# A change to a kernel

A Trainium2 kernel in raw Bass. Each change is traced through the code before it is run; then its result is given, and at the end why.

## The inputs

From the reference program:

~~~python
kernel_name = 'mk_adj_preln_d1_adj_r2_fe6a57'
_drawn_inputs = setup_inputs
def setup_inputs(seed: int=0):
    np.random.seed(seed)
    _w = jnp.asarray
    def _rec_inputs():
        import jax
        import jax.numpy as jnp
        _gk = jax.random.key(seed)
        x = -1.003e-05 + 0.01 * jax.random.normal(jax.random.fold_in(_gk, 1), (8192, 128), jnp.float32)
        _w = (1.0 + jnp.arange(8192, dtype=jnp.float32)) ** (-0.5)
        _w = _w / _w.mean()
        _pij = jnp.clip(0.00195312 * _w[:, None] * _w[None, :], 0.0, 1.0)
        _a = jax.random.uniform(jax.random.fold_in(_gk, 2), (8192, 8192)) < _pij
        adj = _a.astype(jnp.int32)
        return (x, adj)
    x, adj = _rec_inputs()
    def _L0_gnn_setup():
        import jax, jax.numpy as jnp
        import numpy as np
        EPS = 1e-07
        MAX_NORM = 1.0 - 0.001
        ALPHA = 0.2
        NEG_INF = -9000000000000000.0
        def _proj(x, max_norm=MAX_NORM):
            norm = jnp.clip(jnp.linalg.norm(x, axis=-1, keepdims=True), EPS)
            return jnp.where(norm > max_norm, x / norm * max_norm, x)
        def _logmap0(x):
            norm = jnp.clip(jnp.linalg.norm(x, axis=-1, keepdims=True), EPS, 1.0 - EPS)
            return jnp.arctanh(norm) * x / norm
        def _expmap0(v):
            norm = jnp.clip(jnp.linalg.norm(v, axis=-1, keepdims=True), EPS)
            return jnp.tanh(norm) * v / norm
        key = jax.random.key(seed)
        k1, k2, k3 = jax.random.split(key, 3)
        N, D = (6144, 128)
        x = jax.random.normal(k1, (N, D), dtype=jnp.float32) * 0.01
        adj = jax.random.randint(k2, (N, N), 0, 2, dtype=jnp.int32)
        a = jax.random.normal(k3, (2 * D, 1), dtype=jnp.float32) * 0.2
        a = _proj(a, 0.9)
        return {'x': x, 'adj': adj, 'a': a}
    _L0_gnn_all = _L0_gnn_setup()
    _L0_gnn_in = {k: v for k, v in _L0_gnn_all.items() if k in ('a',)}
    del _L0_gnn_all
    return {'x': x, 'adj': adj, 'L0_gnn_a': _L0_gnn_in['a']}
def setup_inputs(seed=0):
    import zlib
    import numpy as np
    out = dict(_drawn_inputs(seed))
    spreads = {}
    factors = {}
    for name, (base, spread) in spreads.items():
        noise = np.random.default_rng([zlib.crc32(name.encode()), seed]).standard_normal(out[name].shape)
        drawn = base * np.exp(spread * noise) if base else spread * noise
        out[name] = jnp.asarray(drawn.astype(out[name].dtype))
    for name, factor in factors.items():
        out[name] = (out[name] * factor).astype(out[name].dtype)
    return out
~~~

## The kernel

This version passes the check below. Parts that the changes do not touch are left out, as marked.

~~~python
from contextlib import ExitStack
import concourse.bass as bass
from concourse import mybir
ALU = mybir.AluOpType
ACT = mybir.ActivationFunctionType
AX_X = mybir.AxisListType.X
F32 = mybir.dt.float32
BF16 = mybir.dt.bfloat16
I32 = mybir.dt.int32
RMAX = bass.bass_isa.ReduceOp.max
P = 128
def gat_kernel(nc: bass.Bass, x: bass.AP, adj: bass.AP, att: bass.AP, out: bass.AP,
               a8_dram: bass.AP, brow_dram: bass.AP):
    N, D = x.shape
    NT = N // P
    R = 4
    BLK = R * P
    NB = N // BLK
    QW = 2048
    NQ = N // QW
    SQ = QW // P
    ST = N // P
    DV = D + 1
    SLOPE = 0.2
    UP = 1.0 - SLOPE
    LN_EPS = 1e-5
    EPS = 1e-7
    NMAX = 1.0 - 2.0 ** -23
    MAX_NORM = 1.0 - 0.001
    BSC = 2.0 ** -24
    MARGIN = 80.0
    CH = 8
    NCH = NT // CH
    VD = 12
    LAG = 1
    QRING = 6
    D_OF_16 = (0, 3)
    T_OF_16 = (5, 8, 11, 13)
    V_OF_16 = D_OF_16 + T_OF_16
    TC = len(T_OF_16)
    MC = (SQ - TC) * P
    BANKS, LEAD, AHEAD = 5, 3, 4
    SQUARES_AT, TANH_AT, SCALED_AT = 9, 39, 44
    CONSTANTS = (0.5, 1.5)
    C_HALF, C_3HALF = range(2)
    ROOT_MAGIC = 0x5F3759DF
    TINY = 1e-30
    assert NB * BLK == N and D == P and SQ == 16 and ST == NQ * SQ
    with ExitStack() as ctx:
        def sb(name, shape, dt=F32):
            return ctx.enter_context(nc.sbuf_tensor(name, shape, dt))
        def psum(name, shape, dt=F32):
            return ctx.enter_context(nc.psum_tensor(name, shape, dt))
        def sem(name):
            return ctx.enter_context(nc.semaphore(name))
        s_sb = sb("s_sb", [P, QRING * R * QW], BF16)
        v = sb("v", [P, NT, DV])
        sc = sb("sc", [P, R * TC * P], BF16)
        mt = sb("mt", [P, 2, R * TC, P], BF16)
        brow = sb("brow", [P, N], BF16)
        junk = sb("junk", [P, QW], BF16)
# ... lines 62 to 65 left out
        flag = sb("flag", [P, 2, R])
        musum = sb("musum", [P, DV])
        ident = sb("ident", [P, P])
        identb = sb("identb", [P, P], BF16)
# ... lines 70 to 99 left out
        mu_ps = acc[:, 512:512 + DV]
# ... lines 101 to 105 left out
        mt_in = [sem(f"mt_in{i}") for i in range(2)]
# ... lines 107 to 121 left out
        v_act = sem("v_act")
        mu_ok = sem("mu_ok")
        mu_out = sem("mu_out")
        mx_ok = sem("mx_ok")
        mxg_ok = sem("mxg_ok")
# ... lines 127 to 132 left out
        a8_in = [sem(f"a8_in{p}") for p in range(2)]
        dve_c = sem("dve_c")
        pool_c = sem("pool_c")
        signs = sem("signs")
        signs_act = sem("signs_act")
        rowmax = sem("rowmax")
        diag_ok = sem("diag_ok")
        flag_ok = sem("flag_ok")
        bits_ok = sem("bits_ok")
        masked = sem("masked")
        t_ok = sem("t_ok")
        score_ok = sem("score_ok")
        summed = sem("summed")
        exp_ok = sem("exp_ok")
        pv_ok = sem("pv_ok")
        first_ok = sem("first_ok")
        acc_out = sem("acc_out")
        sq_ok = sem("sq_ok")
        seed_ok = sem("seed_ok")
# ... lines 152 to 161 left out
        x_view = x.rearrange("(t p) d -> p t d", p=P)
        block = ctx.enter_context(nc.Block())
        def mask_at(quarter, r, n=1):
            c = (quarter % QRING * R + r) * QW
            return s_sb[:, c:c + n * QW]
        def vd(t):
            return v[:, t, 0:D]
        def bank_of(b, pair):
            return (2 * b + pair) % 3 * 512
        def is_d(g):
            return g % 16 in D_OF_16
        def is_t(g):
            return g % 16 in T_OF_16
        def is_v(g):
            return g % 16 in V_OF_16
        def tile_of(g):
            k = g % 16
            if is_t(g):
                return SQ - TC + T_OF_16.index(k)
            return k - sum(t < k for t in T_OF_16)
        def col_of(g):
            return g % ST // SQ * SQ + tile_of(g)
        def upto(g, steps):
            return g // 16 * len(steps) + sum(k < g % 16 for k in steps)
        def d_upto(g):
            return upto(g, D_OF_16)
        def v_upto(g):
            return upto(g, V_OF_16)
        def v_at(n):
            return n // len(V_OF_16) * 16 + V_OF_16[n % len(V_OF_16)]
        def a_upto(g):
            return g - v_upto(g)
        def m_upto(g):
            return g - upto(g, T_OF_16)
        def bank(g):
            return mb[m_upto(g) % BANKS]
        def bank_before(g):
            n = m_upto(g) - BANKS
            per = 16 - TC
            return n // per * 16 + [k for k in range(16) if k not in T_OF_16][n % per]
        def wait_mask(engine, item):
            if item < R:
                engine.wait_ge(signs, item // 2 + 1)
            elif item < NQ * R:
                engine.wait_ge(signs_act, item - R + 1)
            else:
                engine.wait_ge(signs, (item - NQ * R) // 2 + 1 + R // 2)
        def wait_entries(engine, item):
            q = item // R
            engine.wait_ge(adj_in[item % (QRING * R)], 16 * (q // QRING + 1))
        @block.sync
        def _(sp):
            for c in range(NCH):
                sp.dma_start(v[:, c * CH:(c + 1) * CH, 0:D],
                             x_view[:, c * CH:(c + 1) * CH, :]).then_inc(x_in[c], 16)
                if c == 0:
                    for k in range(2):
                        sp.dma_start(avec[:, k:k + 1], att[k * P:(k + 1) * P, :]).then_inc(a_in, 16)
            sp.wait_ge(rows_sb, 1)
            sp.dma_start(a8_dram.rearrange("(t p) -> t p", p=P), tr_a[:, :]).then_inc(rows_out, 16)
            sp.wait_ge(rows_out, 16)
            sp.dma_start(a8row[:, 0:BLK], a8_dram[0:BLK].partition_broadcast(P)).then_inc(a8_in[0], 16)
            def scores(b):
                if b != 1:
                    sp.wait_ge(t_ok, v_upto((b - 1) * ST))
                    sp.wait_ge(score_ok, a_upto((b - 1) * ST))
                sp.dma_start(a8row[:, b % 2 * BLK:b % 2 * BLK + BLK],
                             a8_dram[b * BLK:b * BLK + BLK].partition_broadcast(P)).then_inc(a8_in[b % 2], 16)
            def rows(t, b):
                return t[b * BLK:b * BLK + BLK, :].rearrange("(r p) d -> p r d", p=P)
            def store(b):
                sp.wait_ge(ob_ok, 16 * (b + 1))
                sp.dma_start(rows(out, b), ob[:, :, :]).then_inc(out_ok, 16)
            def transpose(q):
                sp.wait_ge(scaled, q + 1)
                if q >= 2:
                    sp.wait_ge(t_ok, v_upto((q - 1) * SQ))
                sp.dma_start_transpose(mt[:, q % 2, :, :], sc[:, :]).then_inc(mt_in[q % 2], 16)
            scores(1)
            transpose(0)
            for b in range(NB):
                transpose(b * NQ + 1)
                if 0 < b < NB - 1:
                    scores(b + 1)
                transpose(b * NQ + 2)
                transpose(b * NQ + 3)
                if b > 0:
                    store(b - 1)
                if b + 1 < NB:
                    transpose(b * NQ + 4)
                else:
                    sp.dma_start(xb[:, :, :], rows(x, b)).then_inc(xb_in, 16)
            for pair in range(2):
                sp.wait_ge(last_ok, pair + 1)
                rows_of = slice((NB - 1) * BLK + 2 * pair * P, (NB - 1) * BLK + (2 * pair + 2) * P)
                sp.dma_start(out[rows_of, :].rearrange("(r p) d -> p r d", p=P), ob[:, 2 * pair:2 * pair + 2, :]
                             ).then_inc(out_ok, 16)
            sp.wait_ge(out_ok, 16 * (NB + 1))
        @block.gpsimd
        def _(pool):
            G = nc.gpsimd
            G.memset(ident[:, :], 0.0).then_inc(pool_c, 1)
            G.memset(ones[:, :], 1.0)
            G.memset(half[:, :], 0.5)
            pool.wait_ge(pool_c, 1)
            G.affine_select(out=ident[:, :], in_=ident[:, :], compare_op=ALU.not_equal, fill=1.0,
                            base=0, pattern=[[-1, P]], channel_multiplier=1).then_inc(pool_c, 1)
            pool.wait_ge(pool_c, 2)
            G.tensor_copy(identb[:, :], ident[:, :]).then_inc(consts, 1)
            G.memset(v[:, :, D:DV], 1.0).then_inc(v_ones, 1)
            for c, value in enumerate(CONSTANTS):
                last = G.memset(con[:, c, :], value)
            last.then_inc(pool_c, 1)
            pool.wait_ge(pool_c, 3)
            links = [3]
            def chain(ins):
                links[0] += 1
                ins.then_inc(pool_c, 1)
                pool.wait_ge(pool_c, links[0])
            def load(q):
                if q >= NB * NQ:
                    return
                b, k = q // NQ, q % NQ
                if q >= QRING:
                    pool.wait_ge(masked, d_upto((q - QRING + 1) * SQ))
                    pool.wait_ge(summed, a_upto((q - QRING + 1) * SQ))
                    pool.wait_ge(scaled, q - QRING + 1)
                for r in range(R):
                    G.dma_start(mask_at(q, r), adj[b * BLK + r * P:b * BLK + (r + 1) * P, k * QW:(k + 1) * QW]
                                ).then_inc(adj_in[(q * R + r) % (QRING * R)], 16)
            def root(done):
                y, w = fs[:, 4, :], fs[:, 3, :]
                pool.wait_ge(seed_ok, done)
                chain(G.tensor_tensor(fs[:, 1, :], fs[:, 2, :], con[:, C_HALF, :], ALU.mult))
                for k in range(3):
                    chain(G.tensor_tensor(w, y, y, ALU.mult))
                    chain(G.tensor_tensor(w, w, fs[:, 1, :], ALU.mult))
                    chain(G.tensor_tensor(w, con[:, C_3HALF, :], w, ALU.subtract))
                    chain(G.tensor_tensor(y, y, w, ALU.mult))
                G.tensor_tensor(fs[:, 5, :], fs[:, 2, :], y, ALU.mult).then_inc(root_ok, 1)
            def add_x(done):
                pool.wait_ge(ob_mul, R * done)
                G.dma_start(ob[:, :, :], x[(done - 1) * BLK:done * BLK, :].rearrange("(r p) d -> p r d", p=P),
                            accum_op=ALU.add).then_inc(ob_ok, 16)
            pool.wait_ge(x_in[4], 16)
            for q in range(NQ):
                load(q)
            pool.wait_ge(mx_ok, 1)
            G.partition_all_reduce(mxg[:, 0:3], mx[:, 0:3], P, RMAX).then_inc(mxg_ok, 1)
            pool.wait_ge(ab_ok, 1)
            for q in range(NQ, QRING):
                load(q)
            chain(G.tensor_tensor(fs[:, 1, :], con[:, C_HALF, :], con[:, C_HALF, :], ALU.mult))
            for b in range(NB):
                if b > 0:
                    load(b * NQ + 5)
                load(b * NQ + 6)
                if b > 0:
                    root(b)
                load(b * NQ + 7)
                if b > 0:
                    add_x(b)
                load(b * NQ + 8)
        @block.scalar
        def _(act):
            def sign(item):
                wait_entries(act, item)
                of = mask_at(item // R, item % R)
                nc.scalar.activation(of, of, ACT.Sign).then_inc(signs_act, 1)
            def score(g):
                b, j = g // ST, col_of(g)
                act.wait_ge(a8_in[b % 2], b // 2 * 16 + 16)
                if m_upto(g) < BANKS:
                    act.wait_ge(bits_ok, 1)
                elif is_d(bank_before(g)):
                    act.wait_ge(t_ok, v_upto(bank_before(g) + 1))
                else:
                    act.wait_ge(exp_ok, bank_before(g) + 1)
                nc.scalar.activation(bank(g)[:, :], a8row[:, b % 2 * BLK:b % 2 * BLK + BLK], ACT.Relu,
                                     bias=rbias[:, j:j + 1]).then_inc(score_ok, 1)
            def exp_step(g):
                j = col_of(g)
                if is_v(g):
                    act.wait_ge(t_ok, v_upto(g + 1))
                    source, offset = t_sb[:, v_upto(g) % 3, :], bias[:, j:j + 1]
                else:
                    act.wait_ge(summed, a_upto(g + 1))
                    source, offset = bank(g)[:, :], pbias[:, j:j + 1]
                if g >= 4:
                    act.wait_ge(pv_ok, g - 3)
                nc.scalar.activation(p_sb[:, g % 4, :], source, ACT.Exp, bias=offset).then_inc(exp_ok, 1)
            def square(done, r):
                act.wait_ge(acc_out, 2 * done)
                nc.scalar.activation(sq[:, r, :], acc_sb[:, r, 0:D], ACT.Square, accum_out=fs[:, 11, r:r + 1]
                                     ).then_inc(sq_ok, 1)
            def scaled_sum(done, r):
                act.wait_ge(gain_ok, done)
                if done > 1:
                    act.wait_ge(out_ok, 16 * (done - 1))
                nc.scalar.activation(ob[:, r, :], acc_sb[:, r, 0:D], ACT.Copy, scale=fs[:, 10, r:r + 1]
                                     ).then_inc(ob_mul, 1)
            def tanh(done):
                act.wait_ge(tanh_in, done)
                nc.scalar.activation(fs[:, 7, :], fs[:, 6, :], ACT.Tanh).then_inc(tanh_ok, 1)
            def act_block(b):
                for j in range(ST):
                    g = b * ST + j
                    if b > 0 and SQUARES_AT <= j < SQUARES_AT + R:
                        square(b, j - SQUARES_AT)
                    if b > 0 and j == TANH_AT:
                        tanh(b)
                    if b > 0 and SCALED_AT <= j < SCALED_AT + R:
                        scaled_sum(b, j - SCALED_AT)
                    exp_step(g)
                    if g + AHEAD < NB * ST and not is_v(g + AHEAD):
                        score(g + AHEAD)
            act.wait_ge(consts, 1)
            nc.scalar.activation(glob[:, 5:6], half[:, 0:1], ACT.Sqrt).then_inc(sqrt_ok, 1)
            for c in range(NCH + 1):
                for t in range(c * CH, min((c + 1) * CH, NT)):
                    if t == c * CH:
                        act.wait_ge(mean_ok, c + 1)
                    if t % 4 != 3:
                        nc.scalar.activation(vd(t), vd(t), ACT.Relu, bias=st[:, 6, t:t + 1]).then_inc(relu_act, 1)
                if c == NCH - 1:
                    act.wait_ge(stats_ok, 1)
                    nc.scalar.activation(st[:, 4, :], st[:, 3, :], ACT.Sqrt).then_inc(sqrt_ok, 1)
                for g in range(max(c - 1, 0) * CH // 4, c * CH // 4):
                    act.wait_ge(ut_ps, g + 1)
                    nc.scalar.activation(u_t[:, g * 512:(g + 1) * 512], mb[g % 4][:, :], ACT.Copy
                                         ).then_inc(ut_sb, 1)
                    if g == NT // 4 - 4:
                        act.wait_ge(norm_ok, 1)
                        nc.scalar.activation(st[:, 8, :], st[:, 7, :], ACT.Sqrt).then_inc(sqrt_ok, 1)
                    if g == NT // 4 - 3:
                        act.wait_ge(log_in, 1)
                        nc.scalar.activation(st[:, 11, :], st[:, 10, :], ACT.Ln).then_inc(log_ok, 1)
                    if g >= 8:
                        sign(g - 4)
            act.wait_ge(rows_ps, 1)
            nc.scalar.activation(tr_a[:, :], tr_ps[0:NT, 0:P], ACT.Copy).then_inc(rows_sb, 1)
            for n in range(NT // 4):
                act.wait_ge(brow_ps, n + 1)
                nc.scalar.activation(brow[:, n * 4 * P:(n + 1) * 4 * P], mb[n % 4][:, :], ACT.Copy
                                     ).then_inc(brow_sb, 1)
                if n % 4 == 3:
                    sign(12 + n // 4)
            for t in range(VD, NT):
                nc.scalar.activation(vd(t), vd(t), ACT.Copy, scale=st[:, 13, t:t + 1]).then_inc(v_act, 1)
            for g in range(AHEAD):
                if not is_v(g):
                    score(g)
            for b in range(NB):
                act_block(b)
            tanh(NB)
        @block.vector
        def _(dve):
            links = [0]
            def link(ins):
                links[0] += 1
                ins.then_inc(dve_c, 1)
                dve.wait_ge(dve_c, links[0])
            V = nc.vector
            def make_mask(item):
                if item >= NB * NQ * R:
                    return
                wait_entries(dve, item)
                wait_entries(dve, item + 1)
                of = mask_at(item // R, item % R, 2)
                V.tensor_scalar(of, of, 1.0, None, ALU.min).then_inc(signs, 1)
# ... lines 432 to 513 left out
            def row_max(item, product=junk[:, :]):
                k, r = item // R % NQ, item % R
                V.tensor_tensor_reduce(product, mask_at(item // R, r), brow[:, k * QW:(k + 1) * QW], 1.0,
                                       -1.0, ALU.mult, ALU.max, pm[:, r, k:k + 1]).then_inc(rowmax, 1)
            def scale(q):
                if q >= NB * NQ:
                    return
                if q > 0:
                    dve.wait_ge(mt_in[(q - 1) % 2], 16 * ((q - 1) // 2 + 1))
                for r in range(R):
                    last = V.tensor_scalar(sc[:, r * TC * P:(r + 1) * TC * P], mask_at(q, r)[:, MC:QW],
                                           rs[:, 4, r:r + 1], None, ALU.mult)
                last.then_inc(scaled, 1)
            maxima = [NQ * R]
            def next_max(item):
                if item < NB * NQ * R:
                    wait_mask(dve, item)
                    dve.wait_ge(rowmax, maxima[0])
                    row_max(item)
                    maxima[0] += 1
            def after(n):
                dve.wait_ge(dve_c, n)
            def counted(ins):
                links[0] += 1
                ins.then_inc(dve_c, 1)
                return links[0]
            def row_stats(b, stage):
                if stage == 0:
                    dve.wait_ge(rowmax, maxima[0])
                    counted(V.tensor_reduce(rs[:, 0, :], pm[:, :, :], AX_X, ALU.max))
                if stage == 1:
                    after(links[0])
                    V.scalar_tensor_tensor(rs[:, 1, :], rs[:, 0, :], -1.0 / BSC, aoff[:, b * R:b * R + R],
                                           ALU.mult, ALU.add)
                    V.tensor_scalar(flag[:, b % 2, :], rs[:, 0, :], 0.0, None, ALU.is_le).then_inc(flag_ok, 1)
                    counted(V.tensor_scalar(rs[:, 2, :], rs[:, 0, :], -SLOPE / BSC, glob[:, 2:3],
                                            ALU.mult, ALU.add))
                if stage == 2:
                    after(links[0])
                    counted(V.tensor_tensor(rs[:, 4, :], rs[:, 1, :], rs[:, 2, :], ALU.min))
                if stage == 3:
                    if b > 1:
                        dve.wait_ge(masked, d_upto((b - 1) * ST))
                        dve.wait_ge(summed, a_upto((b - 1) * ST))
                    after(links[0])
                    for r in range(R):
                        c = b % 2 * BLK + r * P
                        last = V.tensor_scalar(diag[:, c:c + P], identb[:, :], rs[:, 4, r:r + 1], None, ALU.mult)
                    last.then_inc(diag_ok, 1)
            def step(g):
                b, j, n = g // ST, col_of(g), v_upto(g)
                scores, t = a8row[:, b % 2 * BLK:b % 2 * BLK + BLK], t_sb[:, n % 3, :]
                if n >= 3:
                    dve.wait_ge(exp_ok, v_at(n - 3) + 1)
                if is_d(g):
                    dve.wait_ge(masked, d_upto(g) + 1)
                    offsets = bank(g)[:, :]
                else:
                    q, c = g // SQ, T_OF_16.index(g % 16)
                    dve.wait_ge(mt_in[q % 2], 16 * (q // 2 + 1))
                    offsets = mt[:, q % 2, :, :].rearrange("p (r c) k -> p r c k", c=TC)[:, :, c, :]
                    scores, t = scores.rearrange("p (r k) -> p r k", k=P), t.rearrange("p (r k) -> p r k", k=P)
                V.scalar_tensor_tensor(t, scores, nb8[:, j:j + 1], offsets, ALU.max, ALU.add).then_inc(t_ok, 1)
            x2, y = fs[:, 2, :], fs[:, 4, :]
            def fin_sums(done, pair):
                if pair == 0:
                    dve.wait_ge(first_ok, done)
                    if 1 < done < NB:
                        dve.wait_ge(ob_mul, R * (done - 1))
                else:
                    dve.wait_ge(pv_ok, done * ST)
                for r in (2 * pair, 2 * pair + 1):
                    c = bank_of(done - 1, pair) + r % 2 * DV
                    last = V.scalar_tensor_tensor(acc_sb[:, r, :], musum[:, :], flag[:, (done - 1) % 2, r:r + 1],
                                                  acc[:, c:c + DV], ALU.mult, ALU.add)
                last.then_inc(acc_out, 1)
            def fin_den(done):
                dve.wait_ge(acc_out, 2 * done)
                counted(V.reciprocal(fs[:, 0, :], acc_sb[:, :, D]))
            def fin_squares(done, stage):
                if stage == 0:
                    dve.wait_ge(sq_ok, R * done)
                after(links[0])
                counted(V.tensor_tensor(fs[:, 11, :], fs[:, 11, :], fs[:, 0, :], ALU.mult))
            def fin_seed(done, stage):
                after(links[0])
                if stage == 0:
                    counted(V.tensor_scalar(x2, fs[:, 11, :], TINY, None, ALU.max))
                else:
                    V.tensor_scalar(y.bitcast(I32), x2.bitcast(I32), -0.5, float(ROOT_MAGIC),
                                    ALU.mult, ALU.add).then_inc(seed_ok, 1)
            def fin_norm(done):
                dve.wait_ge(root_ok, done)
                V.tensor_scalar(fs[:, 6, :], fs[:, 5, :], EPS, None, ALU.max).then_inc(tanh_in, 1)
                V.tensor_scalar(fs[:, 8, :], y, 1.0 / EPS, None, ALU.min).then_inc(inv_ok, 1)
            def fin_gain(done, stage):
                if stage == 0:
                    dve.wait_ge(tanh_ok, done)
                    dve.wait_ge(inv_ok, done)
                    counted(V.scalar_tensor_tensor(fs[:, 9, :], fs[:, 7, :], MAX_NORM, fs[:, 8, :], ALU.min,
                                                   ALU.mult))
                else:
                    after(links[0])
                    V.tensor_tensor(fs[:, 10, :], fs[:, 9, :], fs[:, 0, :], ALU.mult).then_inc(gain_ok, 1)
            def finish(b, k, slot):
                if (k, slot) == (0, 1):
                    fin_sums(b, 0)
                    fin_sums(b, 1)
                if (k, slot) == (0, 2):
                    fin_den(b)
                if (k, slot) in ((1, 0), (1, 1)):
                    fin_squares(b, slot)
                if (k, slot) in ((1, 2), (1, 3)):
                    fin_seed(b, slot - 2)
                if (k, slot) == (2, 2):
                    fin_norm(b)
                if (k, slot) in ((2, 4), (2, 5)):
                    fin_gain(b, slot - 4)
            def dve_block(b):
                dve.wait_ge(a8_in[b % 2], b // 2 * 16 + 16)
                for k in range(NQ):
                    item = (b + 1) * (NQ * R) + R * k
                    for slot in range(len(V_OF_16)):
                        step(b * ST + k * SQ + V_OF_16[slot])
                        if b > 0:
                            finish(b, k, slot)
                        if (b, k, slot) == (0, 0, 0):
                            dve.wait_ge(mu_ok, 1)
                            V.tensor_copy(musum[:, :], mu_ps).then_inc(mu_out, 1)
                            scale(0)
                        if slot == 0:
                            if (b, k) != (0, 0):
                                next_max(item + 1)
                            else:
                                make_mask(item)
                        if slot == 1:
                            make_mask(item + 2)
                            if b == 0 and k < 2:
                                next_max(NQ * R + k)
                        if slot == 2:
                            next_max(item + 2)
                        if slot == 3:
                            next_max(item + 3)
                        if slot == 4 and k < NQ - 1:
                            scale(b * NQ + k + 1)
                            make_mask(item + 4)
                        if slot == 4 and k == NQ - 1:
                            if b + 1 < NB:
                                row_stats(b + 1, 0)
                                row_stats(b + 1, 1)
                            make_mask(item + 4)
                            if b + 1 < NB:
                                row_stats(b + 1, 2)
                                row_stats(b + 1, 3)
                            scale(b * NQ + k + 1)
                        if slot == 5:
                            next_max(item + 4)
            for k in range(NQ):
                dve.wait_ge(brow_sb, 4 * (k + 1))
                for r in range(R):
                    wait_mask(dve, R * k + r)
                    if R * k + r >= 2:
                        dve.wait_ge(rowmax, R * k + r - 1)
                    row_max(R * k + r, (junk[:, :], junk_p)[r % 2])
            dve.wait_ge(consts, 1)
            for stage in range(4):
                row_stats(0, stage)
            for b in range(NB):
                dve_block(b)
            b = NB - 1
            dve.wait_ge(ob_mul, R * b)
            fin_sums(NB, 0)
            fin_sums(NB, 1)
            dve.wait_ge(acc_out, 2 * NB)
            counted(V.reciprocal(fs[:, 0, :], acc_sb[:, :, D]))
            after(counted(V.tensor_tensor(sq[:, :, :], acc_sb[:, :, 0:D], acc_sb[:, :, 0:D], ALU.mult)))
            counted(V.tensor_reduce(fs[:, 11, :], sq[:, :, :], AX_X, ALU.add))
            fin_squares(NB, 1)
            fin_squares(NB, 1)
            after(links[0])
            after(counted(V.tensor_scalar(x2, fs[:, 11, :], TINY, None, ALU.max)))
# ... lines 695 to 703 left out
            V.tensor_scalar(fs[:, 8, :], y, 1.0 / EPS, None, ALU.min).then_inc(inv_ok, 1)
            fin_gain(NB, 0)
            fin_gain(NB, 1)
            dve.wait_ge(gain_ok, NB)
            dve.wait_ge(xb_in, 16)
            dve.wait_ge(out_ok, 16 * b)
# ... lines 710 to 715 left out
        def _(pe):
            T = nc.tensor
            pe.wait_ge(consts, 1)
            pe.wait_ge(a_in, 32)
            for g in range(NT // 4 + 2):
                if g < NT // 4:
                    pe.wait_ge(relu_act, 3 * g + 3)
                    pe.wait_ge(relu_dve, g + 1)
                    if g >= 4:
                        pe.wait_ge(ut_sb, g - 3)
                    for k in range(4):
                        last = T.transpose(mb[g % 4][:, k * P:(k + 1) * P], vd(4 * g + k), ident[:, :])
                    last.then_inc(ut_ps, 1)
                if g >= 2:
                    pe.wait_ge(ut_sb, g - 1)
                    for t in range(4 * (g - 2), 4 * (g - 1)):
                        last = T.matmul(ab_ps[:, t, :], u_t[:, t * P:(t + 1) * P], avec[:, :],
                                        start=True, stop=True)
            last.then_inc(ab_ok, 1)
            pe.wait_ge(rows_in, 1)
            T.transpose(tr_ps[0:NT, 0:P], a8[:, :], ident[:, :]).then_inc(rows_ps, 1)
            for n in range(NT // 4):
                if n >= 4:
                    pe.wait_ge(brow_sb, n - 3)
                for k in range(4):
                    last = T.matmul(mb[n % 4][:, k * P:(k + 1) * P],
                                    bcol[:, 4 * n + k:4 * n + k + 1].broadcast_to([P, P]), identb[:, :],
                                    start=True, stop=True)
                last.then_inc(brow_ps, 1)
            pe.wait_ge(brow_sb, NT // 4)
            for full in mb:
                for r in range(R):
                    last = T.matmul(full[:, r * P:(r + 1) * P], identb[:, :], identb[:, :],
                                    start=(r == 0), stop=True, skip_group_check=True)
            last.then_inc(bits_ok, 1)
            pe.wait_ge(v_dve, 1)
            pe.wait_ge(v_ones, 1)
            for t in range(NT):
                if t >= VD:
                    pe.wait_ge(v_act, t - VD + 1)
                last = T.matmul(mu_ps, ones[:, :], v[:, t, :], start=(t == 0), stop=(t == NT - 1))
            last.then_inc(mu_ok, 1)
            def mask_step(g):
                if is_t(g):
                    return
                b, q, c = g // ST, g // SQ, tile_of(g) * P
                if g % ST == 0:
                    pe.wait_ge(diag_ok, b + 1)
                if g % SQ == 0:
                    wait_mask(pe, R * q + R - 1)
                if not is_d(g):
                    pe.wait_ge(score_ok, a_upto(g + 1))
                elif m_upto(g) >= BANKS and is_d(bank_before(g)):
                    pe.wait_ge(t_ok, v_upto(bank_before(g) + 1))
                elif m_upto(g) >= BANKS:
                    pe.wait_ge(exp_ok, bank_before(g) + 1)
                for r in range(R):
                    last = T.matmul(bank(g)[:, r * P:(r + 1) * P], mask_at(q, r)[:, c:c + P],
                                    diag[:, b % 2 * BLK + r * P:b % 2 * BLK + (r + 1) * P],
                                    start=(is_d(g) and r == 0), stop=True, skip_group_check=True)
                last.then_inc(masked if is_d(g) else summed, 1)
            def product_step(g, pairs=(0, 1)):
                b, j = g // ST, g % ST
                pe.wait_ge(exp_ok, g + 1)
                for pair in pairs:
                    if j == 0 and b > 0:
                        pe.wait_ge(acc_out, 2 * b - 2 + pair)
                    if g == 0 and pair == 1:
                        pe.wait_ge(mu_out, 1)
                    for r in (2 * pair, 2 * pair + 1):
                        c = bank_of(b, pair) + r % 2 * DV
                        last = T.matmul(acc[:, c:c + DV], p_sb[:, g % 4, r * P:(r + 1) * P], v[:, col_of(g), :],
                                        start=(j == 0 and r % 2 == 0), stop=True, skip_group_check=True)
                    if pair == 0 and j == ST - 1:
                        last.then_inc(first_ok, 1)
                if 1 in pairs:
                    last.then_inc(pv_ok, 1)
            TOTAL = NB * ST
            for g in range(LEAD):
                mask_step(g)
            for g in range(0, TOTAL + LAG, 2):
                for ahead in (g + LEAD, g + LEAD + 1):
                    if ahead < TOTAL:
                        mask_step(ahead)
                if g > 0 and (g - LAG - 1) % ST == 0:
                    product_step(g - LAG - 1, (1,))
                for behind in (g - LAG, g - LAG + 1):
                    if 0 <= behind < TOTAL:
                        product_step(behind, (0,) if behind % ST == 0 else (0, 1))
def kernel(x, adj, L0_gnn_a):
    import numpy as _np
# ... lines 807 to 811 left out
    for name, value in (("x", x), ("adj", adj), ("att", L0_gnn_a)):
        a = _np.ascontiguousarray(value)
        arrays[f"in_{name}_dram"] = a
        args.append(nc.dram_tensor(f"in_{name}_dram", a.shape, _mybir.dt.from_np(a.dtype), kind="ExternalInput").ap())
    n, d = arrays["in_x_dram"].shape
    args.append(nc.dram_tensor("out_0_dram", (n, d), _mybir.dt.float32, kind="ExternalOutput").ap())
    args.append(nc.dram_tensor("a8_rows_dram", (n,), _mybir.dt.float32, kind="Internal").ap())
    args.append(nc.dram_tensor("b_rows_dram", (n,), _mybir.dt.bfloat16, kind="Internal").ap())
# ... lines 820 to 823 left out
~~~

## The check

Each version is built for the chip and then run in the instruction-level simulator with its race detector on. The run must end, and the outputs must be finite and agree with the reference within bounds. A version can fail by a data race, a semaphore race, a deadlock, NaN or inf, wrong values, a read of memory that it has not written, or a refusal by the build. The simulator fills memory that was never written with NaN and refuses most reads of bytes that still belong to an earlier tile.

## Change 1, to the kernel above

~~~diff
--- before.py
+++ after.py
@@ -34,13 +34,11 @@
     VD = 12
     LAG = 1
     QRING = 6
-    D_OF_16 = (0, 3)
-    T_OF_16 = (5, 8, 11, 13)
-    V_OF_16 = D_OF_16 + T_OF_16
+    T_OF_16 = (3, 6, 9, 12, 15)
     TC = len(T_OF_16)
     MC = (SQ - TC) * P
     BANKS, LEAD, AHEAD = 5, 3, 4
-    SQUARES_AT, TANH_AT, SCALED_AT = 9, 39, 44
+    SQUARES_AT, TANH_AT, SCALED_AT = 9, 41, 49
     CONSTANTS = (0.5, 1.5)
     C_HALF, C_3HALF = range(2)
     ROOT_MAGIC = 0x5F3759DF
@@ -139,7 +137,6 @@
         diag_ok = sem("diag_ok")
         flag_ok = sem("flag_ok")
         bits_ok = sem("bits_ok")
-        masked = sem("masked")
         t_ok = sem("t_ok")
         score_ok = sem("score_ok")
         summed = sem("summed")
@@ -168,12 +165,8 @@
             return v[:, t, 0:D]
         def bank_of(b, pair):
             return (2 * b + pair) % 3 * 512
-        def is_d(g):
-            return g % 16 in D_OF_16
         def is_t(g):
             return g % 16 in T_OF_16
-        def is_v(g):
-            return g % 16 in V_OF_16
         def tile_of(g):
             k = g % 16
             if is_t(g):
@@ -183,12 +176,10 @@
             return g % ST // SQ * SQ + tile_of(g)
         def upto(g, steps):
             return g // 16 * len(steps) + sum(k < g % 16 for k in steps)
-        def d_upto(g):
-            return upto(g, D_OF_16)
         def v_upto(g):
-            return upto(g, V_OF_16)
+            return upto(g, T_OF_16)
         def v_at(n):
-            return n // len(V_OF_16) * 16 + V_OF_16[n % len(V_OF_16)]
+            return n // len(T_OF_16) * 16 + T_OF_16[n % len(T_OF_16)]
         def a_upto(g):
             return g - v_upto(g)
         def m_upto(g):
@@ -245,11 +236,11 @@
                     scores(b + 1)
                 transpose(b * NQ + 2)
                 transpose(b * NQ + 3)
+                if b + 1 < NB:
+                    transpose(b * NQ + 4)
                 if b > 0:
                     store(b - 1)
-                if b + 1 < NB:
-                    transpose(b * NQ + 4)
-                else:
+                if b + 1 == NB:
                     sp.dma_start(xb[:, :, :], rows(x, b)).then_inc(xb_in, 16)
             for pair in range(2):
                 sp.wait_ge(last_ok, pair + 1)
@@ -283,7 +274,6 @@
                     return
                 b, k = q // NQ, q % NQ
                 if q >= QRING:
-                    pool.wait_ge(masked, d_upto((q - QRING + 1) * SQ))
                     pool.wait_ge(summed, a_upto((q - QRING + 1) * SQ))
                     pool.wait_ge(scaled, q - QRING + 1)
                 for r in range(R):
@@ -319,9 +309,9 @@
                 if b > 0:
                     root(b)
                 load(b * NQ + 7)
+                load(b * NQ + 8)
                 if b > 0:
                     add_x(b)
-                load(b * NQ + 8)
         @block.scalar
         def _(act):
             def sign(item):
@@ -333,15 +323,13 @@
                 act.wait_ge(a8_in[b % 2], b // 2 * 16 + 16)
                 if m_upto(g) < BANKS:
                     act.wait_ge(bits_ok, 1)
-                elif is_d(bank_before(g)):
-                    act.wait_ge(t_ok, v_upto(bank_before(g) + 1))
                 else:
                     act.wait_ge(exp_ok, bank_before(g) + 1)
                 nc.scalar.activation(bank(g)[:, :], a8row[:, b % 2 * BLK:b % 2 * BLK + BLK], ACT.Relu,
                                      bias=rbias[:, j:j + 1]).then_inc(score_ok, 1)
             def exp_step(g):
                 j = col_of(g)
-                if is_v(g):
+                if is_t(g):
                     act.wait_ge(t_ok, v_upto(g + 1))
                     source, offset = t_sb[:, v_upto(g) % 3, :], bias[:, j:j + 1]
                 else:
@@ -373,7 +361,7 @@
                     if b > 0 and SCALED_AT <= j < SCALED_AT + R:
                         scaled_sum(b, j - SCALED_AT)
                     exp_step(g)
-                    if g + AHEAD < NB * ST and not is_v(g + AHEAD):
+                    if g + AHEAD < NB * ST and not is_t(g + AHEAD):
                         score(g + AHEAD)
             act.wait_ge(consts, 1)
             nc.scalar.activation(glob[:, 5:6], half[:, 0:1], ACT.Sqrt).then_inc(sqrt_ok, 1)
@@ -409,7 +397,7 @@
             for t in range(VD, NT):
                 nc.scalar.activation(vd(t), vd(t), ACT.Copy, scale=st[:, 13, t:t + 1]).then_inc(v_act, 1)
             for g in range(AHEAD):
-                if not is_v(g):
+                if not is_t(g):
                     score(g)
             for b in range(NB):
                 act_block(b)
@@ -553,7 +541,6 @@
                     counted(V.tensor_tensor(rs[:, 4, :], rs[:, 1, :], rs[:, 2, :], ALU.min))
                 if stage == 3:
                     if b > 1:
-                        dve.wait_ge(masked, d_upto((b - 1) * ST))
                         dve.wait_ge(summed, a_upto((b - 1) * ST))
                     after(links[0])
                     for r in range(R):
@@ -565,14 +552,10 @@
                 scores, t = a8row[:, b % 2 * BLK:b % 2 * BLK + BLK], t_sb[:, n % 3, :]
                 if n >= 3:
                     dve.wait_ge(exp_ok, v_at(n - 3) + 1)
-                if is_d(g):
-                    dve.wait_ge(masked, d_upto(g) + 1)
-                    offsets = bank(g)[:, :]
-                else:
-                    q, c = g // SQ, T_OF_16.index(g % 16)
-                    dve.wait_ge(mt_in[q % 2], 16 * (q // 2 + 1))
-                    offsets = mt[:, q % 2, :, :].rearrange("p (r c) k -> p r c k", c=TC)[:, :, c, :]
-                    scores, t = scores.rearrange("p (r k) -> p r k", k=P), t.rearrange("p (r k) -> p r k", k=P)
+                q, c = g // SQ, T_OF_16.index(g % 16)
+                dve.wait_ge(mt_in[q % 2], 16 * (q // 2 + 1))
+                offsets = mt[:, q % 2, :, :].rearrange("p (r c) k -> p r c k", c=TC)[:, :, c, :]
+                scores, t = scores.rearrange("p (r k) -> p r k", k=P), t.rearrange("p (r k) -> p r k", k=P)
                 V.scalar_tensor_tensor(t, scores, nb8[:, j:j + 1], offsets, ALU.max, ALU.add).then_inc(t_ok, 1)
             x2, y = fs[:, 2, :], fs[:, 4, :]
             def fin_sums(done, pair):
@@ -616,31 +599,27 @@
                     after(links[0])
                     V.tensor_tensor(fs[:, 10, :], fs[:, 9, :], fs[:, 0, :], ALU.mult).then_inc(gain_ok, 1)
             def finish(b, k, slot):
-                if (k, slot) == (0, 1):
+                if (k, slot) == (0, 0):
                     fin_sums(b, 0)
                     fin_sums(b, 1)
-                if (k, slot) == (0, 2):
+                if (k, slot) == (0, 1):
                     fin_den(b)
-                if (k, slot) in ((1, 0), (1, 1)):
-                    fin_squares(b, slot)
-                if (k, slot) in ((1, 2), (1, 3)):
-                    fin_seed(b, slot - 2)
-                if (k, slot) == (2, 2):
+                if (k, slot) in ((0, 4), (1, 0)):
+                    fin_squares(b, k)
+                if (k, slot) in ((1, 1), (1, 2)):
+                    fin_seed(b, slot - 1)
+                if (k, slot) == (2, 1):
                     fin_norm(b)
-                if (k, slot) in ((2, 4), (2, 5)):
-                    fin_gain(b, slot - 4)
+                if (k, slot) in ((2, 3), (2, 4)):
+                    fin_gain(b, slot - 3)
             def dve_block(b):
                 dve.wait_ge(a8_in[b % 2], b // 2 * 16 + 16)
                 for k in range(NQ):
                     item = (b + 1) * (NQ * R) + R * k
-                    for slot in range(len(V_OF_16)):
-                        step(b * ST + k * SQ + V_OF_16[slot])
+                    for slot in range(len(T_OF_16)):
+                        step(b * ST + k * SQ + T_OF_16[slot])
                         if b > 0:
                             finish(b, k, slot)
-                        if (b, k, slot) == (0, 0, 0):
-                            dve.wait_ge(mu_ok, 1)
-                            V.tensor_copy(musum[:, :], mu_ps).then_inc(mu_out, 1)
-                            scale(0)
                         if slot == 0:
                             if (b, k) != (0, 0):
                                 next_max(item + 1)
@@ -650,14 +629,13 @@
                             make_mask(item + 2)
                             if b == 0 and k < 2:
                                 next_max(NQ * R + k)
+                            next_max(item + 2)
                         if slot == 2:
-                            next_max(item + 2)
-                        if slot == 3:
                             next_max(item + 3)
-                        if slot == 4 and k < NQ - 1:
+                        if slot == 3 and k < NQ - 1:
                             scale(b * NQ + k + 1)
                             make_mask(item + 4)
-                        if slot == 4 and k == NQ - 1:
+                        if slot == 3 and k == NQ - 1:
                             if b + 1 < NB:
                                 row_stats(b + 1, 0)
                                 row_stats(b + 1, 1)
@@ -666,7 +644,7 @@
                                 row_stats(b + 1, 2)
                                 row_stats(b + 1, 3)
                             scale(b * NQ + k + 1)
-                        if slot == 5:
+                        if slot == 4:
                             next_max(item + 4)
             for k in range(NQ):
                 dve.wait_ge(brow_sb, 4 * (k + 1))
@@ -678,6 +656,9 @@
             dve.wait_ge(consts, 1)
             for stage in range(4):
                 row_stats(0, stage)
+            scale(0)
+            dve.wait_ge(mu_ok, 1)
+            V.tensor_copy(musum[:, :], mu_ps).then_inc(mu_out, 1)
             for b in range(NB):
                 dve_block(b)
             b = NB - 1
@@ -763,17 +744,12 @@
                     pe.wait_ge(diag_ok, b + 1)
                 if g % SQ == 0:
                     wait_mask(pe, R * q + R - 1)
-                if not is_d(g):
-                    pe.wait_ge(score_ok, a_upto(g + 1))
-                elif m_upto(g) >= BANKS and is_d(bank_before(g)):
-                    pe.wait_ge(t_ok, v_upto(bank_before(g) + 1))
-                elif m_upto(g) >= BANKS:
-                    pe.wait_ge(exp_ok, bank_before(g) + 1)
+                pe.wait_ge(score_ok, a_upto(g + 1))
                 for r in range(R):
                     last = T.matmul(bank(g)[:, r * P:(r + 1) * P], mask_at(q, r)[:, c:c + P],
                                     diag[:, b % 2 * BLK + r * P:b % 2 * BLK + (r + 1) * P],
-                                    start=(is_d(g) and r == 0), stop=True, skip_group_check=True)
-                last.then_inc(masked if is_d(g) else summed, 1)
+                                    start=False, stop=True, skip_group_check=True)
+                last.then_inc(summed, 1)
             def product_step(g, pairs=(0, 1)):
                 b, j = g // ST, g % ST
                 pe.wait_ge(exp_ok, g + 1)
~~~

### Trace

1. The hunks, in order.
- Constants: `D_OF_16` and `V_OF_16` go. `T_OF_16 = (3, 6, 9, 12, 15)`, so TC=5 and MC=11*128=1408. `sc` becomes [128, 2560] bf16 and `mt` [128, 2, 20, 128]. TANH_AT is 41, SCALED_AT 49.
- Semaphore `masked` goes, with `is_d`, `is_v`, `d_upto`; `v_upto` and `v_at` now count T steps.
- SP: `transpose(b*NQ+4)` moves ahead of `store(b-1)`.
- Pool: the `masked` wait goes; `load(b*NQ+8)` precedes `add_x(b)`.
- ACT: `score` and `exp_step` lose the D branches.
- DVE: `row_stats` stage 3 and `step` lose `masked`; `finish` slots move; `scale(0)` and the `musum` copy move before block 0; there are five slots per quarter.
- PE: every non-T mask step waits on `score_ok`, uses `start=False` and increments `summed`.

2. Index functions. NT=64, NB=16, NQ=4, ST=64. Non-T k = 0,1,2,4,5,7,8,10,11,13,14 give `tile_of` 0..10; T k give 11..15. All 16 tiles are covered once, and the largest PE column is 10*128+127=1407, below MC. `bank_before` uses per=11 and a list of 11 entries. For g=4 of a later block, m=44b+3 and n=44b-2, so it is 64b-3, five non-T steps back. This is consistent.

3. Operands of the T path. Are `sc` and `mt` the same size? `sc` has 4*5*128=2560 columns, that is 20 blocks of 128, and `mt[:, q % 2]` is 20x128. `scale` writes `r*TC*P` from `[:, MC:QW]`, 640 columns each. The view `"p (r c) k -> p r c k", c=TC` takes block r*5+c, matching tile 11+c. The transpose is 2-byte, SBUF destination, 128 partitions, from SP, which is what the Trainium skill's DMA page requires. Space grows 1024+2048 bytes per partition. The total cannot be formed because lines 62 to 65 and 70 to 99 are left out; the big printed tensors add to 167168 bytes.

4. PSUM accumulation without `start`. Does `start=False` everywhere accumulate onto the Relu data? The `bits_ok` loop runs over every bank in `mb` with `start=(r == 0)`: r=0 clears the bank and sets columns 0..127, and r=1..3 set the rest. The skill's PSUM page says ACT writes leave the bits alone and a matmul without the first flag adds where they are set. Nothing printed clears the `mb` banks afterwards, since D steps were the only later `start=True` there. `score` for m<5 waits `bits_ok`. The scores are added to, as wanted.

5. Bank reuse. ACT `score(g)` waits `exp_ok, bank_before(g)+1`, which is ACT's own read of the bank finishing; PE waits `score_ok, a_upto(g+1)`; exp waits `summed, a_upto(g+1)`. First trips: ACT scores 0,1,2 (3 is T), PE masks 0,1,2 wait 1,2,3. Then exp(0), score(4), and PE g=0 runs mask 4 with score_ok 4. DVE no longer touches these banks, so each bank alternates ACT, PE, ACT under semaphores.

6. PE/ACT progress. At PE iteration g, masks g+3 and g+4 need at most score(g+4), hence exp(g), hence pv_ok g-3, the product of g-4; products up to g-3 are already issued. bank_before(g+4) is at most g-1. If g is T, exp(g) needs DVE step(g). No cycle arises in the steady state.

7. DVE `step`. Slot n%3 of `t_sb` waits `exp_ok, v_at(n-3)+1`. For g=44 of a block the third T before is 35, so exp_ok 36 is relative to that block. For step 64b+3, v_at gives 64b-7. Both are behind ACT. `mt_in[q%2]` waits 16*(q//2+1); SP's `transpose(q)` waits t_ok 5(q-1), exactly the reads of quarters up to q-2.

8. `scale`. `scale(q+1)` at slot 3 waits transpose(q), which step slot 0 already saw. `scale(0)` now follows `row_stats(0, 3)`, whose `after(links[0])` waits for rs row 4; masks 0..3 were waited for in the row_max loop. The next `scale(1)` waits mt_in[0] 16, so `sc` is not overwritten early.

9. The moved `mu_ok` wait. Can DVE block PE by waiting before block 0? PE reaches mu_ok through brow_sb, bits, v_dve, v_ones and v_act. ACT's v_act follows signs 12..15 and the brow copies, none of which needs DVE block work. diag_ok was already issued. The copy reads the bank at column 512, and PE pair 1 of g=0 waits mu_out, while pair 0 uses bank 0. The bank stays exclusive. `v_dve` is incremented in left-out lines.

10. Row maxima. Block 0: k=0 does 16, 18, 19, 20; k=1 does 21, 17, 22, 23, 24. `next_max(18)` waits signs 4: the two early ones, make_mask(16) and make_mask(18), all issued before it. At k=3, +13, +14, +15 run in slots 0 to 2 and +12 at k=2 slot 4, so `row_stats(b+1, 0)` at slot 3 sees a full `pm`. `next_max(item+4)` overwrites pm only in slot 4, after stage 1's `after`.

11. Diagonal handover. PE mask 64(b+1) sits in iteration 64b+60 and waits diag_ok b+2. DVE issues it after step 64b+60, which needs exp only up to 51. `make_mask(item+4)` between needs load(4b+8), which needs summed through quarter 4b+2 and scaled 4b+3. PE has passed 64b+47 and scale(4b+2) ran at k=1. No loop. The stage 3 wait on `summed, a_upto((b-1)*ST)` now covers all readers of that `diag` half, since every matmul increments `summed`.

12. Pool. The ring slot of quarter q-6 is read by PE masks (summed 11(q-5)), by scale (scaled q-5), and by row_max earlier in DVE order. Dropping `masked` loses nobody. root(b) precedes load(4b+7), needed at k=2 slot 3; seed is issued at k=1 slot 2. load(4(b+1)+5) follows add_x(b), which waits ob_mul 4b from ACT j=49..52 of block b, well before block b+1 needs it.

13. Finish slots. fin_sums still follows step 64b+3, as before; it waits pv_ok 64b, needing exp(64b-1), whose step was issued. PE pair 1 of block b waits acc_out 2b-1, and pair 0 uses bank 2b%3, distinct from (2b-2)%3 and (2b-1)%3. fin_squares at (0,4) waits squares at j=9..12; stage is k, 0 then 1. Seeds are stages 0 and 1. fin_norm follows step 38, ACT tanh is before exp 41, and fin_gain stage 0 follows step 44, needing exp 35 only. Stage 1 follows step 47 (needing exp 38), and scaled_sum is at 49. Each producer is issued before its consumer can block it.

14. SP. transpose(4b+4) waits scaled 4b+5 at k=3 slot 3, and does not need store(b-1). store(b-1) is then needed by scaled_sum(b+1) at j=49 of the next block. scaled_sum(15) waits out_ok 224: stores 0..13, the last issued in SP block 14. `scores(b+1)` waits t_ok 20b and score_ok 44b, matching the new counts. In b=15 the order is transposes, store(14), xb.

15. Weighing. No printed line still names `masked`, `is_d` or `V_OF_16`; whether a left-out line does cannot be seen. The riskiest new access is the matmul with `start=False` onto ACT-written banks, closed by the `bits_ok` loop and `pe.wait_ge(score_ok, a_upto(g + 1))`. The next is the larger `sc` and `mt` in an unseen SBUF total. The forecast is that the version will pass.

Verdict before the run: it passes the check (chance of passing: 86 in 100).

### Result

The version passed the check. It also gave the right result on a Trainium2 chip.

## Why change 1 passed

A near version deadlocked:

~~~text
DeadlockException: Deadlock detected!
simulate(): machine quiescent with 47 timeline(s) still parked — deadlock:
  core 0 I-10840: parked on SemWait { wait: SyncWait { sync_type: semaphore, id: 153, ant_name: Some("mu_out"), wait_mode: sem_ge_imm, wait_value: Some(1), wait_reg: None }, receive_overhead_ns: 29 }
  core 0 I-1466: parked on SemWait { wait: SyncWait { sync_type: semaphore, id: 173, ant_name: Some("t_ok"), wait_mode: sem_ge_imm, wait_value: Some(1), wait_reg: None }, receive_overhead_ns: 8 }
[cut]
~~~

From that version to this one (the hunks that bear on the fault; 11 others are left out):

~~~diff
--- before.py
+++ after.py
@@ -566,12 +553,8 @@
                 if n >= 3:
                     dve.wait_ge(exp_ok, v_at(n - 3) + 1)
-                if is_d(g):
-                    dve.wait_ge(masked, d_upto(g) + 1)
-                    offsets = bank(g)[:, :]
-                else:
-                    q, c = g // SQ, T_OF_16.index(g % 16)
-                    dve.wait_ge(mt_in[q % 2], 16 * (q // 2 + 1))
-                    offsets = mt[:, q % 2, :, :].rearrange("p (r c) k -> p r c k", c=TC)[:, :, c, :]
-                    scores, t = scores.rearrange("p (r k) -> p r k", k=P), t.rearrange("p (r k) -> p r k", k=P)
+                q, c = g // SQ, T_OF_16.index(g % 16)
+                dve.wait_ge(mt_in[q % 2], 16 * (q // 2 + 1))
+                offsets = mt[:, q % 2, :, :].rearrange("p (r c) k -> p r c k", c=TC)[:, :, c, :]
+                scores, t = scores.rearrange("p (r k) -> p r k", k=P), t.rearrange("p (r k) -> p r k", k=P)
                 V.scalar_tensor_tensor(t, scores, nb8[:, j:j + 1], offsets, ALU.max, ALU.add).then_inc(t_ok, 1)
             x2, y = fs[:, 2, :], fs[:, 4, :]
@@ -634,12 +617,8 @@
                 for k in range(NQ):
                     item = (b + 1) * (NQ * R) + R * k
-                    for slot in range(len(V_OF_16)):
-                        step(b * ST + k * SQ + V_OF_16[slot])
+                    for slot in range(len(T_OF_16)):
+                        step(b * ST + k * SQ + T_OF_16[slot])
                         if b > 0:
                             finish(b, k, slot)
-                        if (b, k, slot) == (0, 0, 0):
-                            dve.wait_ge(mu_ok, 1)
-                            V.tensor_copy(musum[:, :], mu_ps).then_inc(mu_out, 1)
-                            scale(0)
                         if slot == 0:
                             if (b, k) != (0, 0):
@@ -678,4 +657,7 @@
             for stage in range(4):
                 row_stats(0, stage)
+            scale(0)
+            dve.wait_ge(mu_ok, 1)
+            V.tensor_copy(musum[:, :], mu_ps).then_inc(mu_out, 1)
             for b in range(NB):
                 dve_block(b)
~~~

The weak point is the first DVE step of block 0. With `T_OF_16 = (3, 6, 9, 12, 15)` it is `step(3)`, which waits `mt_in[q % 2]` for 16. That increment comes from `transpose(0)`, and SP holds it at `sp.wait_ge(scaled, q + 1)`, that is `scaled` 1, which only `scale(0)` gives.

The near version's step constants are not printed. Its PE is at `mu_out`, past the wait for `exp_ok` 1, while `t_ok` is still below 1, so step 0 is not a DVE step there. Its first DVE step is then most likely the T step 3 as well, but `scale(0)` stands after `step(...)` in slot 0. DVE waits for SP and SP for DVE. The message fits: `t_ok` 1 is the wait of ACT's exp for that first step, `exp_step(3)`, and `mu_out` 1 is PE's wait at `g == 0 and pair == 1`, whose copy stands behind the same step. The DVE and SP waits are likely in the cut part. `mu_out` is a consequence, since `step(3)` does not need it.

This version puts `scale(0)`, the `mu_ok` wait and the `musum` copy before `dve_block(0)`. `scale(0)` needs only masks 0 to 3 and `rs[:, 4]`, both ready by then.

The kernel before the change had the late `scale(0)` too. There slot 0 was D step 0, which waited on `masked` and not on `mt_in`, and the first T step was 5.

The rule, that a producer must not stand behind its own consumer on one in-order queue, comes from the code; the message shows the deadlock.

The trace in hindsight. The outcome was reached, but the deciding risk was only half closed. Step 7 has the `mt_in` wait and step 8 sees that `scale(0)` moved, yet step 8 tests only its inputs and the reuse of `sc`. It does not say that `step(3)` would wait on `scale(0)` through `transpose(0)`. Step 9 tests the moved `mu_ok` wait soundly.

Step 11 is false in "every matmul increments `summed`": one increment falls on the last of the four matmuls of each non-T mask step, and product matmuls give `pv_ok` or `first_ok`. Its conclusion about `diag` stands.

Steps 3, 9 and 15 leaned on left-out lines (SBUF total, `v_dve`, other uses of removed names). The pass settles the build, the space and the names; the chip run gave the right result.

To carry over. When the first step of an in-order engine changes kind, follow its new wait through the other engines back to the producer, and check that the producer is issued before that step on the same engine.
